# Issue order of the row-list gather and the place lookup in the first batch of the single-key path

A Trainium2 kernel in Tile, reviewed for correctness before it was run.

## The reference

~~~python
import numpy as np
import jax
import jax.numpy as jnp
def _softmax(x, axis=-1):
    return jax.nn.softmax(x, axis=axis)
def _gelu(x):
    return jax.nn.gelu(x, approximate=True)
def _silu(x):
    return jax.nn.silu(x)
def _sigmoid(x):
    return jax.nn.sigmoid(x)
def _layernorm(x, axis=-1, eps=1e-5):
    m = jnp.mean(x, axis=axis, keepdims=True)
    v = jnp.var(x, axis=axis, keepdims=True)
    return (x - m) / jnp.sqrt(v + eps)
def _scatter_add(tgt, idx, src, axis=0):
    return tgt.at[idx].add(src)
def _segment_sum(src, seg, n):
    return jax.ops.segment_sum(src, seg, n)
kernel_name = 'mk_adj_preln_d2_adj_512_86c548'
def setup_inputs(seed: int = 0):
    np.random.seed(seed)
    _w = jnp.asarray
    def _rec_inputs():
        import jax
        import jax.numpy as jnp
        _gk = jax.random.key(seed)
        x = -0.0003929 + 0.9999 * jax.random.normal(jax.random.fold_in(_gk, 1), (32, 512, 512), jnp.float32)
        _w = (1.0 + jnp.arange(512, dtype=jnp.float32)) ** -0.5
        _w = _w / _w.mean()
        _pij = jnp.clip(0.0078125 * _w[:, None] * _w[None, :], 0.0, 1.0)
        _a = jax.random.uniform(jax.random.fold_in(_gk, 2), (512, 512)) < _pij
        _a = jnp.logical_or(_a, jnp.eye(512, dtype=bool))
        _af = _a.astype(jnp.float32)
        _af = _af * jax.random.uniform(jax.random.fold_in(_gk, 3), (512, 512), jnp.float32, 0.05, 1)
        adj = _af
        return x, adj
    x, adj = _rec_inputs()
    def _L0_gnn_setup():
        import jax, jax.numpy as jnp
        import numpy as np
        B, N, D, O = (8, 4096, 512, 512)
        key = jax.random.key(seed)
        k1, k2, k3, k4 = jax.random.split(key, 4)
        x = jax.random.normal(k1, (B, N, D), dtype=jnp.float32)
        adj = jax.random.uniform(k2, (N, N), dtype=jnp.float32)
        weight = jax.random.normal(k3, (D, O), dtype=jnp.float32) * 0.02
        bias = jax.random.normal(k4, (O,), dtype=jnp.float32) * 0.02
        return {'x': x, 'adj': adj, 'weight': weight, 'bias': bias}
    _L0_gnn_all = _L0_gnn_setup()
    _L0_gnn_in = {k: v for k, v in _L0_gnn_all.items() if k in ('weight', 'bias', )}
    del _L0_gnn_all
    def _L1_gnn_setup():
        import jax, jax.numpy as jnp
        import numpy as np
        B, N, D, H = (4, 2048, 512, 8)
        HD = D // H
        key = jax.random.key(seed)
        ks = jax.random.split(key, 10)
        x = jax.random.normal(ks[0], (B, N, D), dtype=jnp.float32)
        adj = (jax.random.uniform(ks[1], (N, N)) < 0.1).astype(jnp.float32)
        s = 1.0 / np.sqrt(D)
        Wq = jax.random.normal(ks[2], (D, D), dtype=jnp.float32) * s
        Wk = jax.random.normal(ks[3], (D, D), dtype=jnp.float32) * s
        Wv = jax.random.normal(ks[4], (D, D), dtype=jnp.float32) * s
        Wo = jax.random.normal(ks[5], (D, D), dtype=jnp.float32) * s
        bq = jnp.zeros((D,), jnp.float32)
        bk = jnp.zeros((D,), jnp.float32)
        bv = jnp.zeros((D,), jnp.float32)
        bo = jnp.zeros((D,), jnp.float32)
        return {'x': x, 'adj': adj, 'Wq': Wq, 'bq': bq, 'Wk': Wk, 'bk': bk, 'Wv': Wv, 'bv': bv, 'Wo': Wo, 'bo': bo}
    _L1_gnn_all = _L1_gnn_setup()
    _L1_gnn_in = {k: v for k, v in _L1_gnn_all.items() if k in ('Wq', 'bq', 'Wk', 'bk', 'Wv', 'bv', 'Wo', 'bo', )}
    del _L1_gnn_all
    return {
        "x": x,
        "adj": adj,
        "L0_gnn_weight": _L0_gnn_in["weight"],
        "L0_gnn_bias": _L0_gnn_in["bias"],
        "L1_gnn_Wq": _L1_gnn_in["Wq"],
        "L1_gnn_bq": _L1_gnn_in["bq"],
        "L1_gnn_Wk": _L1_gnn_in["Wk"],
        "L1_gnn_bk": _L1_gnn_in["bk"],
        "L1_gnn_Wv": _L1_gnn_in["Wv"],
        "L1_gnn_bv": _L1_gnn_in["bv"],
        "L1_gnn_Wo": _L1_gnn_in["Wo"],
        "L1_gnn_bo": _L1_gnn_in["bo"],
    }
def reference(x, adj, L0_gnn_weight, L0_gnn_bias, L1_gnn_Wq, L1_gnn_bq, L1_gnn_Wk, L1_gnn_bk, L1_gnn_Wv, L1_gnn_bv, L1_gnn_Wo, L1_gnn_bo):
    import jax
    import jax.numpy as jnp
    def _L0_gnn_ref(x, adj, weight, bias):
        import jax, jax.numpy as jnp
        import numpy as np
        B, N, D, O = (8, 4096, 512, 512)
        y = jnp.einsum('nm,bmd->bnd', adj, x)
        out = jnp.einsum('bnd,do->bno', y, weight) + bias
        return out
    def _L1_gnn_ref(x, adj, Wq, bq, Wk, bk, Wv, bv, Wo, bo):
        import jax, jax.numpy as jnp
        import numpy as np
        B, N, D, H = (4, 2048, 512, 8)
        HD = D // H
        b, n, d = x.shape
        q = (x @ Wq + bq).reshape(b, n, H, HD)
        k = (x @ Wk + bk).reshape(b, n, H, HD)
        v = (x @ Wv + bv).reshape(b, n, H, HD)
        scores = jnp.einsum('bqhd,bkhd->bhqk', q, k) / jnp.sqrt(jnp.float32(HD))
        scores = scores + (1.0 - adj)[None, None, :, :] * -1000000000.0
        attn = jax.nn.softmax(scores, axis=-1)
        out = jnp.einsum('bhqk,bkhd->bqhd', attn, v).reshape(b, n, d)
        return out @ Wo + bo
    h = jnp.maximum(_layernorm(x, axis=-1), 0.0)
    x = x + _L0_gnn_ref(h, adj, L0_gnn_weight, L0_gnn_bias)
    h = jnp.maximum(_layernorm(x, axis=-1), 0.0)
    x = x + _L1_gnn_ref(h, adj, L1_gnn_Wq, L1_gnn_bq, L1_gnn_Wk, L1_gnn_bk, L1_gnn_Wv, L1_gnn_bv, L1_gnn_Wo, L1_gnn_bo)
    return x
~~~

## The kernel before

This version read memory that it had not written, or went out of bounds:

~~~text
RuntimeError: Attempt to read data for sbuf tensor listed_283 (id: 56) accessed memory that's uninitialized
~~~

~~~python
from contextlib import ExitStack
import concourse.bass as bass
import concourse.tile as tile
from concourse import mybir
from concourse.masks import make_identity
from concourse._compat import with_exitstack
F32 = mybir.dt.float32
I32 = mybir.dt.int32
U32 = mybir.dt.uint32
AF = mybir.ActivationFunctionType
ALU = mybir.AluOpType
AX = mybir.AxisListType
PSUM = bass.MemoryType.PSUM
DRAM = bass.MemoryType.DRAM
P = 128
HD = 64
EPS = 1e-5
NEG = 1e9
R = 3
@with_exitstack
def gnn_two_layers(ctx: ExitStack, tc: tile.TileContext, x, adj, w0, b0, wq, bq, wk, bk, wv, bv, wo, bo, out):
    nc = tc.nc
    B, N, D = x.shape
    C = N // P
    DC = D // P
    keep = ctx.enter_context(tc.tile_pool(name="keep", bufs=1))
    def big(name):
        return keep.tile([P, C, N], F32, name=name)
    xs, hs = [big(f"x{i}") for i in range(5)], [big(f"h0_{i}") for i in range(2)]
    adjT, yT, w0_s, sel = big("adjT"), big("yT"), big("w0_s"), big("sel")
    wv_s, wo_s = xs[3], xs[4]
    b0_r = keep.tile([P, D], F32, name="b0_r")
    used = keep.tile([P, C], F32, name="used")
    before = keep.tile([P, C], F32, name="before")
    idx = keep.tile([P, C, 8], U32, name="idx")
    flag = keep.tile([1, 1], I32, name="flag")
    ident = keep.tile([P, P], F32, name="ident")
    ones = keep.tile([P, P], F32, name="ones")
    mhalf = keep.tile([P, C], F32, name="mhalf")
    kept = dict(xs=xs, hs=hs, adjT=adjT, yT=yT, w0_s=w0_s, sel=sel, wv_s=wv_s, wo_s=wo_s, b0_r=b0_r, used=used,
                before=before, idx=idx, ident=ident, ones=ones, mhalf=mhalf)
    with ExitStack() as tmp, tc.manual_schedule():
        look = tmp.enter_context(tc.tile_pool(name="look", bufs=1))
        small = tmp.enter_context(tc.tile_pool(name="small0", bufs=4))
        ps_l = tmp.enter_context(tc.tile_pool(name="ps_l", bufs=1, space=PSUM))
        mask = look.tile([P, C, N], F32, name="mask")
        for c in range(C):
            nc.sync.dma_start(mask[:, c, :], adj[c * P:(c + 1) * P, :])
            nc.scalar.dma_start(xs[0][:, c, :], x[0, c * P:(c + 1) * P, :])
        make_identity(nc, ident)
        nc.gpsimd.memset(ones, 1.0)
        nc.gpsimd.memset(mhalf, -0.5)
        wt = [look.tile([P, DC, D], F32, name=f"wt{i}") for i in range(2)]
        bt = [look.tile([P, DC], F32, name=f"bt{i}") for i in range(2)]
        for t, v in zip(bt, (bq, bk)):
            nc.gpsimd.dma_start(t, v.rearrange("(c p) -> p c", p=P))
        nc.gpsimd.dma_start(b0_r, bass.AP(tensor=b0.tensor, offset=b0.offset, ap=[[0, P], [1, D]]))
        def load_w(eng, t, w):
            eng.dma_start(t, w.rearrange("(c p) o -> p c o", p=P))
        load_w(nc.scalar, wt[0], wq)
        load_w(nc.sync, wt[1], wk)
        load_w(nc.scalar, w0_s, w0)
        if B > 1:
            load_w(nc.sync, xs[1], x[1])
        load_w(nc.scalar, wv_s, wv)
        load_w(nc.sync, wo_s, wo)
        norms = [Norm(nc, small, mhalf, xs[0], hs[0], [0, 1]), Norm(nc, small, mhalf, xs[0], hs[0], [2, 3])]
        pts = [ps_l.tile([P, C, P], F32, name=f"pt{m}") for m in range(C)]
        for c in range(C):
            for m in range(C):
                nc.tensor.transpose(pts[m][:, c, :], mask[:, c, m * P:(m + 1) * P], ident)
            norms[c // 2].stats(c % 2)
            if c == 1:
                norms[0].power()
            if c == 2:
                norms[0].offset()
        norms[1].power()
        for i in range(2):
            norms[0].relu(i)
        for m in range(C):
            eng = (nc.scalar.copy, nc.scalar.copy, nc.vector.tensor_copy, nc.vector.tensor_copy)[m]
            eng(adjT[:, m, :], pts[m].rearrange("p c q -> p (c q)"))
        norms[1].offset()
        for i in range(2):
            norms[1].relu(i)
        sums = look.tile([P, 4], F32, name="sums")
        top = look.tile([P, C, 8], F32, name="top")
        for c in range(C):
            nc.vector.tensor_scalar(mask[:, c, :], mask[:, c, :], 1.0, NEG, op0=ALU.subtract, op1=ALU.mult)
            nc.vector.max(top[:, c, :], mask[:, c, :])
            nc.vector.tensor_scalar(sel[:, c, :], mask[:, c, :], top[:, c, 0:1], None, op0=ALU.is_equal)
        both = look.tile([P, N], F32, name="both")
        nc.vector.tensor_add(both, sel[:, 0, :], sel[:, 1, :])
        for c in range(2, C):
            nc.vector.tensor_add(both, both, sel[:, c, :])
        gap = look.tile([P, C], F32, name="gap")
        nc.vector.tensor_sub(gap, top[:, :, 0], top[:, :, 1])
        least = look.tile([P, 1], F32, name="least")
        nc.vector.tensor_reduce(least, gap, AX.X, ALU.min)
        for d in range(DC):
            ps = ps_l.tile([P, N], F32, name="mm", bufs=2)
            for m in range(C):
                nc.tensor.matmul(ps, hs[0][:, m, d * P:(d + 1) * P], adjT[:, m, :], start=(m == 0), stop=(m == C - 1))
            nc.scalar.copy(yT[:, d, :], ps)
            if d < 2:
                nc.scalar.activation(wt[d], wt[d], AF.Square, accum_out=sums[:, 2 * d:2 * d + 1])
            if d == 2:
                for i in range(2):
                    nc.scalar.activation(bt[i], bt[i], AF.Square, accum_out=sums[:, 2 * i + 1:2 * i + 2])
                few = ps_l.tile([P, 4, C], F32, name="few")
                for m in range(C):
                    nc.tensor.matmul(few[:, 0, m:m + 1], both[:, m * P:(m + 1) * P], ones[:, 0:1], start=True, stop=True)
                nc.vector.tensor_scalar_min(used, few[:, 0, :], 1.0)
                many = ps_l.tile([P, 4, C], F32, name="many")
                nc.tensor.matmul(many[:, 0, :], ones, used, start=True, stop=True)
                nc.tensor.matmul(many[:, 1, :], ones, sums, start=True, stop=True)
        rows = look.tile([P, 1], F32, name="rows")
        nc.vector.tensor_reduce(rows, many[:, 0, :], AX.X, ALU.add)
        nc.vector.tensor_scalar(rows, rows, float(R * P), None, op0=ALU.is_le)
        need = look.tile([P, 1], F32, name="need")
        nc.vector.tensor_reduce(need, many[:, 1, :], AX.X, ALU.add)
        nc.vector.tensor_scalar(need, need, 130.0, 1000.0, op0=ALU.mult, op1=ALU.add)
        sure = look.tile([P, 1], F32, name="sure")
        nc.vector.tensor_tensor(sure, least, need, ALU.is_gt)
        nc.vector.tensor_mul(sure, sure, rows)
        nc.tensor.matmul(few[0:1, 1, 0:1], sure, ones[:, 0:1], start=True, stop=True)
        nc.vector.tensor_copy(flag, few[0:1, 1, 0:1])
        nc.vector.memset(before[:, 0:1], 0.0)
        for m in range(1, C):
            nc.vector.tensor_add(before[:, m:m + 1], before[:, m - 1:m], many[:, 0, m - 1:m])
        for c in range(C):
            nc.vector.max_index(idx[:, c, :], top[:, c, :], mask[:, c, :])
    single = nc.values_load(flag[0:1, 0:1])
    with tc.If(single > P - 1) as cmp:
        single_path(tc, x, bv, bo, out, kept)
    with cmp.Else():
        general_path(tc, x, adj, wq, bq, wk, bk, bv, bo, out, kept)
class Norm:
    def __init__(self, nc, small, mhalf, src, dst, chunks):
        self.nc, self.small, self.mhalf = nc, small, mhalf
        self.src, self.dst, self.chunks = src, dst, chunks
        n = len(chunks)
        self.mv = small.tile([P, n, nc.vector.BN_AGGR_DIM], F32, name="mv")
        self.rstd = small.tile([P, n], F32, name="rstd")
        self.off = small.tile([P, n], F32, name="off")
    def stats(self, i):
        st = self.small.tile([P, self.nc.vector.BN_STATS_DIM], F32, name="st")
        self.nc.vector.bn_stats(st, self.src[:, self.chunks[i], :])
        self.nc.vector.bn_aggr(self.mv[:, i, :], st)
    def power(self):
        n = len(self.chunks)
        ve = self.small.tile([P, n], F32, name="ve")
        self.nc.vector.tensor_scalar_add(ve, self.mv[:, :, 1], EPS)
        self.nc.gpsimd.tensor_tensor(self.rstd, ve, self.mhalf[:, 0:n], ALU.pow)
    def offset(self):
        self.nc.vector.scalar_tensor_tensor(self.off, self.mv[:, :, 0], -1.0, self.rstd, op0=ALU.mult, op1=ALU.mult)
    def relu(self, i):
        c = self.chunks[i]
        self.nc.scalar.activation(self.dst[:, c, :], self.src[:, c, :], AF.Relu,
                                  bias=self.off[:, i:i + 1], scale=self.rstd[:, i:i + 1])
@with_exitstack
def single_path(ctx: ExitStack, tc: tile.TileContext, x, bv, bo, out, kept):
    nc = tc.nc
    B, N, D = x.shape
    C, DC = N // P, D // P
    HALF = N // 2
    xs, hs, adjT, yT, w0_s, sel, wv_s, wo_s, b0_r, used, before, idx, ident, ones, mhalf = (
        kept[k] for k in ("xs", "hs", "adjT", "yT", "w0_s", "sel", "wv_s", "wo_s", "b0_r", "used", "before", "idx",
                          "ident", "ones", "mhalf"))
    consts = ctx.enter_context(tc.tile_pool(name="consts", bufs=1))
    work = ctx.enter_context(tc.tile_pool(name="work", bufs=1))
    small = ctx.enter_context(tc.tile_pool(name="small", bufs=4))
    ps_m = ctx.enter_context(tc.tile_pool(name="ps_m", bufs=6, space=PSUM))
    ps_t = ctx.enter_context(tc.tile_pool(name="ps_t", bufs=2, space=PSUM))
    dram = ctx.enter_context(tc.tile_pool(name="dram", bufs=3, space=DRAM))
    X, H0 = {0: xs[0], 1: xs[1]}, {0: hs[0]}
    H0S, H1, HS, HC, HT, HTS, Z = {}, {}, {}, {}, {}, {}, {}
    def load_x(b):
        X[b] = xs[b % 5]
        for c in range(C):
            nc.sync.dma_start(X[b][:, c, :], x[b, c * P:(c + 1) * P, :])
    def blk(t, chunks, cols, half=HALF):
        return t[:, 2 * chunks:2 * chunks + 2, cols * half:(cols + 1) * half]
    def sum_a(s, t, i, half=HALF):
        a11, a12, a21, a22 = blk(t, 0, 0, half), blk(t, 1, 0, half), blk(t, 0, 1, half), blk(t, 1, 1, half)
        if i == 0:
            nc.vector.tensor_add(s[:, 0], a21, a22)
        elif i == 1:
            nc.vector.tensor_sub(s[:, 1], s[:, 0], a11)
        elif i == 2:
            nc.vector.tensor_sub(s[:, 2], a11, a21)
        else:
            nc.vector.tensor_sub(s[:, 3], a12, s[:, 1])
    def sum_b(s, t, i):
        b11, b12, b21, b22 = blk(t, 0, 0), blk(t, 0, 1), blk(t, 1, 0), blk(t, 1, 1)
        if i == 0:
            nc.vector.tensor_sub(s[:, 0], b12, b11)
        elif i == 1:
            nc.vector.tensor_sub(s[:, 1], b22, s[:, 0])
        elif i == 2:
            nc.vector.tensor_sub(s[:, 2], b22, b12)
        else:
            nc.vector.tensor_sub(s[:, 3], b21, s[:, 1])
    def product(a, sa, bt, sb, take, half=HALF):
        def gemm(bank, lhs, rhs, first):
            for m in range(half // P):
                for k in range(2):
                    nc.tensor.matmul(bank[:, m, :], lhs[:, k, m * P:(m + 1) * P], rhs[:, k, :],
                                     start=(first and m == 0 and k == 0), stop=(k == 1), skip_group_check=True)
        u, v, w = None, None, None
        for piece in ("p1", "p5", "u2", "c11", "c22", "c12", "c21"):
            if piece == "p1":
                u = bank = ps_m.tile([P, 2, HALF], F32, name="mm")
                gemm(u, blk(a, 0, 0, half), blk(bt, 0, 0), True)
            elif piece == "p5":
                v = bank = ps_m.tile([P, 2, HALF], F32, name="mm")
                gemm(v, sa[:, 0], sb[:, 0], True)
            elif piece == "u2":
                bank = u
                gemm(u, sa[:, 1], sb[:, 1], False)
            elif piece == "c11":
                w = bank = ps_m.tile([P, 2, HALF], F32, name="mm")
                gemm(w, blk(a, 1, 0, half), blk(bt, 1, 0), True)
            elif piece == "c22":
                bank = u
                gemm(u, sa[:, 2], sb[:, 2], False)
            elif piece == "c12":
                bank = v
                gemm(v, sa[:, 3], blk(bt, 1, 1), False)
            else:
                bank = u
                gemm(u, blk(a, 1, 1, half), sb[:, 3], False)
            meanwhile = yield
            for f in meanwhile or ():
                f()
            take(piece, bank)
    PLACE = {"p1": (0, 0), "p5": (1, 1), "u2": (0, 1), "c11": (0, 0), "c22": (1, 1), "c12": (0, 1), "c21": (1, 0)}
    def take_new(t):
        def take(piece, bank):
            dst = blk(t, *PLACE[piece])
            if piece in ("c11", "c22", "c12"):
                nc.vector.tensor_add(dst, bank, dst)
            else:
                nc.scalar.copy(dst, bank)
        return take
    def take_z(t, b):
        def take(piece, bank):
            i, k = PLACE[piece]
            cols = slice(k * HALF, (k + 1) * HALF)
            dst = t[:, i, cols]
            nc.vector.tensor_add(dst, bank[:, 0, :], dst if piece in ("c11", "c22", "c12") else cvo[:, cols])
            if piece in ("c12", "c21"):
                nc.sync.dma_start(Z[b][i * P:(i + 1) * P, :], t[:, i, :])
        return take
    def take_onto(t):
        def take(piece, bank):
            dst = blk(t, *PLACE[piece])
            nc.vector.tensor_add(dst, bank, dst)
        return take
    adjT_s, w0_t, wvo_t = (consts.tile([P, 4, 2, HALF], F32, name=n) for n in ("adjT_s", "w0_t", "wvo_t"))
    wvo = consts.tile([P, DC, D], F32, name="wvo")
    cvo = consts.tile([P, D], F32, name="cvo")
    bv_c = consts.tile([P, DC], F32, name="bv_c")
    listed = consts.tile([P, R], I32, name="listed")
    place = consts.tile([P, C], I32, name="place")
    pos = consts.tile([P, C], F32, name="pos")
    yTs = sel.rearrange("p c (a n) -> p c a n", a=2)
    wvT = work.tile([P, DC, D], F32, name="zs")
    def fold_weights():
        for j in range(DC):
            pt = ps_t.tile([P, DC, P], F32, name="pt")
            for i in range(DC):
                nc.tensor.transpose(pt[:, i, :], wv_s[:, i, j * P:(j + 1) * P], ident)
            nc.scalar.copy(wvT[:, j, :], pt.rearrange("p c q -> p (c q)"))
            if j % 2 == 1:
                for f in (yield) or ():
                    f()
        for i in range(DC):
            ps = ps_m.tile([P, D], F32, name="mm")
            for j in range(DC):
                nc.tensor.matmul(ps, wvT[:, j, i * P:(i + 1) * P], wo_s[:, j, :], start=(j == 0), stop=(j == DC - 1))
            for f in (yield) or ():
                f()
            nc.scalar.copy(wvo[:, i, :], ps)
        ps = ps_m.tile([P, D], F32, name="mm")
        nc.tensor.matmul(ps, ones, part, start=True, stop=True)
        for f in (yield) or ():
            f()
        nc.vector.tensor_add(cvo, ps, cvo)
    part = work.tile([P, D], F32, name="part")
    def bias_part(j):
        if j == 0:
            nc.vector.tensor_scalar_mul(part, wo_s[:, 0, :], bv_c[:, 0:1])
        else:
            nc.vector.scalar_tensor_tensor(part, wo_s[:, j, :], bv_c[:, j:j + 1], part, op0=ALU.mult, op1=ALU.add)
    num = ctx.enter_context(tc.tile_pool(name="num", bufs=1))
    upper = num.tile([P, P], F32, name="upper")
    number = num.tile([P, R, P], F32, name="number")
    row = num.tile([P, C], F32, name="row")
    hit = num.tile([P, 2, R, P], F32, name="hit")
    def number_rows():
        nc.gpsimd.affine_select(out=upper, in_=ones, compare_op=ALU.is_ge, fill=0.0, base=-1,
                                pattern=[[1, P]], channel_multiplier=-1)
        counts = ps_t.tile([P, DC, P], F32, name="pt")
        nc.tensor.matmul(counts[:, 0, :], ones, upper, start=True, stop=True)
        nc.tensor.matmul(counts[:, 1, 0:C], upper, used, start=True, stop=True)
        nc.tensor.matmul(counts[:, 2, 0:1], upper, ones[:, 0:1], start=True, stop=True)
        for r in range(R):
            nc.vector.tensor_scalar_add(number[:, r, :], counts[:, 0, :], float(r * P))
        nc.vector.tensor_add(pos, counts[:, 1, 0:C], before)
        for m in range(C):
            nc.vector.tensor_scalar_add(row[:, m:m + 1], counts[:, 2, 0:1], float(m * P))
        nc.vector.tensor_mul(row, row, used)
    def list_rows(m):
        nc.vector.tensor_scalar(hit[:, min(m, 1)], number, pos[:, m:m + 1], row[:, m:m + 1],
                                op0=ALU.is_equal, op1=ALU.mult)
        if m > 0:
            nc.vector.tensor_add(hit[:, 0], hit[:, 0], hit[:, 1])
    def end_list():
        found = ps_t.tile([P, DC, P], F32, name="pt")
        for r in range(R):
            nc.tensor.matmul(found[:, 0, r:r + 1], hit[:, 0, r, :], ones[:, 0:1], start=True, stop=True)
        nc.vector.tensor_copy(listed, found[:, 0, 0:R])
    def places():
        numbers = num.tile([P, C], I32, name="numbers")
        nc.vector.tensor_copy(numbers, pos)
        table = dram.tile([N, 1], I32, name="table", bufs=1)
        nc.gpsimd.dma_start(table.rearrange("(c p) o -> p (c o)", p=P), numbers)
        for c in range(C):
            nc.gpsimd.indirect_dma_start(
                out=place[:, c:c + 1], out_offset=None, in_=table,
                in_offset=bass.IndirectOffsetOnAxis(ap=idx[:, c, 0:1], axis=0))
    def norm(src, dst, chunks):
        return Norm(nc, small, mhalf, src, dst, chunks)
    def ln0(b):
        H0[b] = hs[b % 2]
        return norm(X[b], H0[b], range(C))
    def add_b0(b, c):
        nc.vector.tensor_add(X[b][:, c, :], X[b][:, c, :], b0_r)
    def h0_sum(b, i):
        if i == 0:
            H0S[b] = work.tile([P, 4, 2, HALF], F32, name="h0s")
        sum_a(H0S[b], H0[b], i)
    def yT_sum(b, i):
        sum_a(yTs, yT, i)
    def aggregate(b):
        return product(H0[b], H0S[b], adjT, adjT_s, take_new(yT))
    def layer0(b):
        return product(yT, yTs, w0_s, w0_t, take_onto(X[b]))
    def layer0_rows(b):
        for c in range(C):
            bank = ps_m.tile([P, D], F32, name="mm")
            for d in range(DC):
                nc.tensor.matmul(bank, yT[:, d, c * P:(c + 1) * P], w0_s[:, d, :], start=(d == 0), stop=(d == DC - 1))
            for f in (yield) or ():
                f()
            nc.vector.tensor_add(X[b][:, c, :], bank, X[b][:, c, :])
    def put_h(b, c):
        if c == 0:
            HS[b] = dram.tile([N, D], F32, name="hs")
        nc.sync.dma_start(HS[b].rearrange("(c p) d -> p c d", p=P)[:, c:c + 2, :], H1[b][:, c:c + 2, :])
    def get_h(b):
        HC[b] = work.tile([P, R, D], F32, name="hc")
        for r in range(R):
            nc.gpsimd.indirect_dma_start(
                out=HC[b][:, r, :], out_offset=None, in_=HS[b],
                in_offset=bass.IndirectOffsetOnAxis(ap=listed[:, r:r + 1], axis=0))
    def transpose_h(b, r):
        if r == 0:
            HT[b] = work.tile([P, DC, R * P], F32, name="hT")
        pt = ps_t.tile([P, DC, P], F32, name="pt")
        for d in range(DC):
            nc.tensor.transpose(pt[:, d, :], HC[b][:, r, d * P:(d + 1) * P], ident)
        nc.scalar.copy(HT[b][:, :, r * P:(r + 1) * P], pt)
    def hT_sum(b, i):
        if i == 0:
            HTS[b] = work.tile([P, 4, 2, P], F32, name="hTs")
        sum_a(HTS[b], HT[b], i, P)
    def layer1(b):
        Z[b] = dram.tile([R * P, D], F32, name="z")
        zs = work.tile([P, R, D], F32, name="zs")
        bank = ps_m.tile([P, 2, HALF], F32, name="mm")
        flat = bank.rearrange("p a n -> p (a n)")
        for d in range(DC):
            nc.tensor.matmul(flat, HT[b][:, d, 2 * P:3 * P], wvo[:, d, :], start=(d == 0), stop=(d == DC - 1))
            if d % 2 == 1:
                for f in (yield) or ():
                    f()
        nc.vector.tensor_add(zs[:, 2, :], flat, cvo)
        nc.sync.dma_start(Z[b][2 * P:3 * P, :], zs[:, 2, :])
        yield from product(HT[b], HTS[b], wvo, wvo_t, take_z(zs, b), P)
    def finish(b):
        for c in range(C):
            nc.gpsimd.indirect_dma_start(
                out=X[b][:, c, :], out_offset=None, in_=Z[b],
                in_offset=bass.IndirectOffsetOnAxis(ap=place[:, c:c + 1], axis=0), compute_op=ALU.add)
    def store(b):
        for c in range(C):
            nc.sync.dma_start(out[b, c * P:(c + 1) * P, :], X[b][:, c, :])
    def run(steps, work_by_step):
        if steps is None:
            for todo in work_by_step:
                for f in todo:
                    f()
            return
        next(steps)
        for todo in work_by_step:
            try:
                steps.send(todo)
            except StopIteration:
                return
    with tc.manual_schedule():
        nc.gpsimd.dma_start(bv_c, bv.rearrange("(c p) -> p c", p=P))
        nc.gpsimd.dma_start(cvo, bass.AP(tensor=bo.tensor, offset=bo.offset, ap=[[0, P], [1, D]]))
        for b in range(B + 2):
            todo = [[] for _ in range(23)]
            def put(batch, step, f, *args):
                if 0 <= batch < B:
                    todo[step].append(lambda: f(batch, *args))
            put(b - 2, 1, finish)
            put(b + 2, 2, load_x)
            for i in range(4 if b > 0 else 0):
                put(b + 1, i, h0_sum, i)
            for r in range(R):
                put(b - 1, 3 + r, transpose_h, r)
            for step, c in ((4, 0), (5, 1), (9, 2), (10, 3)):
                put(b + 1, step, add_b0, c)
            if b < B:
                H1[b] = work.tile([P, C, D], F32, name="h1")
                halves = [norm(X[b], H1[b], [0, 1]), norm(X[b], H1[b], [2, 3])]
            put(b, 6, lambda b: halves[0].stats(0))
            put(b, 6, lambda b: halves[0].stats(1))
            put(b, 6, lambda b: halves[0].power())
            put(b, 7, lambda b: halves[1].stats(0))
            put(b, 7, lambda b: halves[0].offset())
            put(b, 8, lambda b: halves[0].relu(0))
            put(b, 8, lambda b: halves[1].stats(1))
            put(b, 8, lambda b: halves[1].power())
            put(b, 9, lambda b: halves[0].relu(1))
            put(b, 9, put_h, 0)
            put(b, 9, lambda b: halves[1].offset())
            put(b, 10, lambda b: halves[1].relu(0))
            put(b, 10, lambda b: halves[1].relu(1))
            put(b, 11, put_h, 2)
            put(b - 2, 12, store)
            put(b, 13, get_h)
            for step, i in ((11, 0), (11, 1), (12, 2), (12, 3)):
                put(b - 1, step, hT_sum, i)
            for step, i in ((14, 0), (15, 1), (18, 2), (20, 3)):
                put(b + 1, step, yT_sum, i)
            ahead = []
            put(b + 2, 13, lambda b: ahead.append(ln0(b)))
            for step, c in ((13, 0), (14, 1), (15, 2), (16, 3)):
                put(b + 2, step, lambda b, c: ahead[0].stats(c), c)
            put(b + 2, 17, lambda b: ahead[0].power())
            put(b + 2, 18, lambda b: ahead[0].offset())
            for step, c in ((18, 0), (19, 1), (20, 2), (21, 3)):
                put(b + 2, step, lambda b, c: ahead[0].relu(c), c)
            if b == 0:
                first = [ln0(1)] if B > 1 else []
                for c in range(C):
                    put(0, c, add_b0, c)
                for step, i in ((0, 0), (0, 1), (0, 2), (1, 3)):
                    put(0, step, lambda b, i: sum_b(adjT_s, adjT, i), i)
                for step, c in ((1, 0), (1, 1), (2, 2), (2, 3)):
                    put(1, step, lambda b, c: first[0].stats(c), c)
                put(1, 2, lambda b: first[0].power())
                put(1, 3, lambda b: first[0].offset())
                for c in range(C):
                    put(1, 3, lambda b, c: first[0].relu(c), c)
                for step, i in ((3, 0), (7, 1), (8, 2), (9, 3)):
                    put(1, step, h0_sum, i)
                todo[3] += todo[4] + todo[5] + todo[6]
                put(0, 9, lambda b: number_rows())
                for m in range(C):
                    put(0, 10 + m, lambda b, m: list_rows(m), m)
                put(0, 13, lambda b: end_list())
                put(0, 14, lambda b: places())
                for step, i in ((15, 0), (16, 1), (16, 2), (17, 3)):
                    put(0, step, lambda b, i: sum_b(w0_t, w0_s, i), i)
                for j in range(DC):
                    put(0, 17 + j // 2, lambda b, j: bias_part(j), j)
                todo[20] += todo[21] + todo[22]
                run(layer0_rows(0), todo[0:4])
            else:
                run(layer0(b) if b < B else None, todo[0:7])
            run(aggregate(b + 1) if b + 1 < B else None, todo[7:14])
            if b == 0:
                run(fold_weights(), todo[14:21])
                for i in range(4):
                    sum_b(wvo_t, wvo, i)
            else:
                run(layer1(b - 1) if b - 1 < B else None, todo[14:23])
@with_exitstack
def general_path(ctx: ExitStack, tc: tile.TileContext, x, adj, wq, bq, wk, bk, bv, bo, out, kept):
    nc = tc.nc
    B, N, D = x.shape
    H = D // HD
    C = N // P
    DC = D // P
    assert N == 512 and D == 512 and DC == H // 2
    xs, hs, adjT, yT, w0_s, mask, wv_s, wo_s, b0_r, ident = (
        kept[k] for k in ("xs", "hs", "adjT", "yT", "w0_s", "sel", "wv_s", "wo_s", "b0_r", "ident"))
    consts = ctx.enter_context(tc.tile_pool(name="consts", bufs=1))
    work = ctx.enter_context(tc.tile_pool(name="work", bufs=2))
    small = ctx.enter_context(tc.tile_pool(name="small", bufs=5))
    ps_s = ctx.enter_context(tc.tile_pool(name="ps_s", bufs=4, space=PSUM))
    ps_t = ctx.enter_context(tc.tile_pool(name="ps_t", bufs=2, space=PSUM))
    ps_m = ctx.enter_context(tc.tile_pool(name="ps_m", bufs=2, space=PSUM))
    X = {}
    def load_x(b):
        X[b] = xs[b % 3]
        for c in range(C):
            nc.sync.dma_start(X[b][:, c, :], x[b, c * P:(c + 1) * P, :])
    def load_w(w, name):
        t = consts.tile([P, DC, D], F32, name=name)
        nc.sync.dma_start(t, w.rearrange("(c p) o -> p c o", p=P))
        return t
    def load_row(v, name):
        t = consts.tile([P, D], F32, name=name)
        nc.gpsimd.dma_start(t, bass.AP(tensor=v.tensor, offset=v.offset, ap=[[0, P], [1, D]]))
        return t
    def load_col(v, name):
        t = consts.tile([P, DC], F32, name=name)
        nc.gpsimd.dma_start(t, v.rearrange("(c p) -> p c", p=P))
        return t
    load_x(0)
    nc.scalar.dma_start(mask, adj.rearrange("(c p) m -> p c m", p=P))
    wq_s, bq_c = load_w(wq, "wq_s"), load_col(bq, "bq_c")
    wk_s, bk_c = load_w(wk, "wk_s"), load_col(bk, "bk_c")
    bv_r, bo_r = load_row(bv, "bv_r"), load_row(bo, "bo_r")
    mhalf = consts.tile([P, 1], F32, name="mhalf")
    nc.gpsimd.memset(mhalf, -0.5)
    for c in range(C):
        nc.vector.tensor_scalar(mask[:, c, :], mask[:, c, :], 1.0, NEG, op0=ALU.subtract, op1=ALU.mult)
    def norm_relu(src, dst):
        st = small.tile([P, nc.vector.BN_STATS_DIM], F32, name="st")
        nc.vector.bn_stats(st, src)
        mv = small.tile([P, nc.vector.BN_AGGR_DIM], F32, name="mv")
        nc.vector.bn_aggr(mv, st)
        ve = small.tile([P, 1], F32, name="ve")
        nc.vector.tensor_scalar_add(ve, mv[:, 1:2], EPS)
        rstd = small.tile([P, 1], F32, name="rstd")
        nc.gpsimd.tensor_tensor(rstd, ve, mhalf, ALU.pow)
        nc.vector.tensor_scalar(dst, src, mv[:, 0:1], 0.0, op0=ALU.subtract, op1=ALU.max)
        nc.scalar.activation(dst, dst, AF.Copy, scale=rstd)
    H0, YT, H1, H1T, Q, K, V, OT = {}, {}, {}, {}, {}, {}, {}, {}
    def ln0(b, c):
        if c == 0:
            H0[b] = hs[0]
        norm_relu(X[b][:, c, :], H0[b][:, c, :])
        nc.gpsimd.tensor_add(X[b][:, c, :], X[b][:, c, :], b0_r)
    def aggregate(b, d):
        if d == 0:
            YT[b] = hs[1]
        ps = ps_m.tile([P, N], F32, name="mm")
        for m in range(C):
            nc.tensor.matmul(ps, H0[b][:, m, d * P:(d + 1) * P], adjT[:, m, :], start=(m == 0), stop=(m == C - 1))
        nc.scalar.copy(YT[b][:, d, :], ps)
    def layer0(b, c):
        ps = ps_m.tile([P, D], F32, name="mm")
        for d in range(DC):
            nc.tensor.matmul(ps, YT[b][:, d, c * P:(c + 1) * P], w0_s[:, d, :], start=(d == 0), stop=(d == DC - 1))
        nc.vector.tensor_add(X[b][:, c, :], ps, X[b][:, c, :])
        H1[b, c] = work.tile([P, D], F32, name="h1", bufs=C)
        norm_relu(X[b][:, c, :], H1[b, c])
        nc.gpsimd.tensor_add(X[b][:, c, :], X[b][:, c, :], bo_r)
    def transpose_h(b, c):
        if c == 0:
            H1T[b] = hs[1]
        pt = ps_t.tile([P, DC, P], F32, name="pt")
        for d in range(DC):
            nc.tensor.transpose(pt[:, d, :], H1[b, c][:, d * P:(d + 1) * P], ident)
        nc.vector.tensor_copy(H1T[b][:, :, c * P:(c + 1) * P], pt)
    def query(b, o):
        if o == 0:
            Q[b] = work.tile([P, DC, N], F32, name="q")
        ps = ps_m.tile([P, N], F32, name="mm")
        for d in range(DC):
            nc.tensor.matmul(ps, wq_s[:, d, o * P:(o + 1) * P], H1T[b][:, d, :], start=(d == 0), stop=(d == DC - 1))
        nc.vector.tensor_scalar(Q[b][:, o, :], ps, bq_c[:, o:o + 1], HD ** -0.5, op0=ALU.add, op1=ALU.mult)
    def key(b, o):
        if o == 0:
            K[b] = work.tile([P, DC, N], F32, name="k")
        ps = ps_m.tile([P, N], F32, name="mm")
        for d in range(DC):
            nc.tensor.matmul(ps, wk_s[:, d, o * P:(o + 1) * P], H1T[b][:, d, :], start=(d == 0), stop=(d == DC - 1))
        nc.scalar.activation(K[b][:, o, :], ps, AF.Identity, bias=bk_c[:, o:o + 1])
    def value(b, c):
        if c == 0:
            V[b] = work.tile([P, C, D], F32, name="v")
        ps = ps_m.tile([P, D], F32, name="mm")
        for d in range(DC):
            nc.tensor.matmul(ps, H1T[b][:, d, c * P:(c + 1) * P], wv_s[:, d, :], start=(d == 0), stop=(d == DC - 1))
        nc.vector.tensor_add(V[b][:, c, :], ps, bv_r)
    E, PT = {}, {}
    STEPS = C * H // 4
    TILES = [(0, 0), (0, 1), (1, 0), (1, 1)]
    def where(g):
        b, r = divmod(g, STEPS)
        p, r = divmod(r, C // 2)
        return b, p, 2 * r
    def scores(g):
        b, p, c0 = where(g)
        tiles = []
        for dc, s in TILES:
            c, rows = c0 + dc, slice(s * HD, (s + 1) * HD)
            ps = ps_s.tile([P, N], F32, name="s")
            nc.tensor.matmul(ps, Q[b][rows, p, c * P:(c + 1) * P], K[b][rows, p, :], start=True, stop=True)
            tiles.append(ps)
        for (dc, s), ps in zip(TILES, tiles):
            e = work.tile([P, N], F32, name="e", bufs=7)
            nc.vector.tensor_add(e, ps, mask[:, c0 + dc, :])
            nmax = small.tile([P, 1], F32, name="nmax")
            nc.vector.tensor_reduce(nmax, e, AX.X, ALU.max, negate=True)
            rs = small.tile([P, 1], F32, name="rs")
            nc.scalar.activation(e, e, AF.Exp, bias=nmax, accum_out=rs)
            ri = small.tile([P, 1], F32, name="ri")
            nc.vector.reciprocal(ri, rs)
            nc.vector.tensor_scalar_mul(e, e, ri)
            E[g, dc, s] = e
    def transpose_p(g, dc, s):
        b, p, c0 = where(g)
        c = c0 + dc
        if c == 0:
            PT[b, p, s] = work.tile([P, C, N], F32, name="pT", bufs=2)
        e = E.pop((g, dc, s))
        pt = ps_t.tile([P, C, P], F32, name="pt")
        for k in range(C):
            nc.tensor.transpose(pt[:, k, :], e[:, k * P:(k + 1) * P], ident)
        nc.scalar.copy(PT[b, p, s][:, :, c * P:(c + 1) * P], pt)
    def attend(b, p):
        if p == 0:
            OT[b] = yT
        ps = ps_m.tile([P, N], F32, name="mm")
        for k in range(C):
            for s in range(2):
                h = 2 * p + s
                nc.tensor.matmul(ps[s * HD:(s + 1) * HD, :], V[b][:, k, h * HD:(h + 1) * HD], PT[b, p, s][:, k, :],
                                 start=(k == 0), stop=(k == C - 1))
        nc.scalar.copy(OT[b][:, p, :], ps)
    def project(b, c):
        ps = ps_m.tile([P, D], F32, name="mm")
        for d in range(DC):
            nc.tensor.matmul(ps, OT[b][:, d, c * P:(c + 1) * P], wo_s[:, d, :], start=(d == 0), stop=(d == DC - 1))
        nc.vector.tensor_add(X[b][:, c, :], ps, X[b][:, c, :])
        nc.sync.dma_start(out[b, c * P:(c + 1) * P, :], X[b][:, c, :])
    plan = {}
    def at(first, piece, ahead, n=4):
        for i in range(n):
            plan.setdefault(divmod(first + i, 4), []).append((piece, ahead, i))
    at(0, aggregate, 1)
    at(4, project, -1)
    at(8, lambda b, i: load_x(b), 2, n=1)
    at(8, layer0, 1)
    at(14, transpose_h, 1)
    at(18, query, 1)
    at(22, key, 1)
    at(26, value, 1)
    at(20, ln0, 2)
    for c in range(C):
        ln0(0, c)
    if B > 1:
        load_x(1)
    for piece in (aggregate, layer0, transpose_h, query, key, value):
        for i in range(4):
            piece(0, i)
    if B > 1:
        for c in range(C):
            ln0(1, c)
    for g in range(B * STEPS + STEPS):
        b, r = divmod(g, STEPS)
        if b < B:
            scores(g)
        for slot, tile_ in enumerate(TILES):
            done = g - 1
            if 0 <= done < B * STEPS:
                transpose_p(done, *tile_)
            for piece, ahead, i in plan.get((r, slot), ()):
                if (b < B and 0 <= b + ahead < B) or (b == B and ahead == -1):
                    piece(b + ahead, i)
        done = g - 1
        if 0 <= done < B * STEPS and done % (C // 2) == C // 2 - 1:
            attend(*where(done)[:2])
_INS = ["x", "adj", "L0_gnn_weight", "L0_gnn_bias", "L1_gnn_Wq", "L1_gnn_bq", "L1_gnn_Wk", "L1_gnn_bk",
        "L1_gnn_Wv", "L1_gnn_bv", "L1_gnn_Wo", "L1_gnn_bo"]
_OUTS = [((32, 512, 512), "float32")]
def kernel(**inputs):
    import numpy as _np
    import concourse.bacc as _bacc
    import concourse.tile as _tile
    from concourse import mybir as _mybir
    from concourse.bass_utils import run_bass_kernel_spmd as _run
    nc = _bacc.Bacc("TRN2", target_bir_lowering=False, num_devices=1)
    arrays, args = {}, []
    for name in _INS:
        a = _np.ascontiguousarray(inputs[name])
        arrays[f"in_{name}_dram"] = a
        args.append(nc.dram_tensor(f"in_{name}_dram", a.shape, _mybir.dt.from_np(a.dtype), kind="ExternalInput").ap())
    for i, (shape, dtype) in enumerate(_OUTS):
        dt = _mybir.dt.from_np(_np.dtype(dtype))
        args.append(nc.dram_tensor(f"out_{i}_dram", shape, dt, kind="ExternalOutput").ap())
    with _tile.TileContext(nc) as tc:
        gnn_two_layers(tc, *args)
    r = _run(nc, [arrays], core_ids=[0])
    got = tuple(r.results[0][f"out_{i}_dram"] for i in range(len(_OUTS)))
    return got[0]
~~~

## The change

The single-key path numbers the key rows in use, lists them in `listed`, gathers only those rows of `h1` from DRAM, and later adds the result back through `place`. In the first trip, the change issues the gather of batch 0 at step 16, after the list has been made. It issues the table write and the four `place` lookups at step 17, behind that gather on the GpSimd queue. Later batches keep the gather at step 13.

~~~diff
--- before.py
+++ after.py
@@ -442,9 +442,9 @@
             put(b, 10, lambda b: halves[1].relu(0))
             put(b, 10, lambda b: halves[1].relu(1))
             put(b, 11, put_h, 2)
             put(b - 2, 12, store)
-            put(b, 13, get_h)
+            put(b, 13 if b > 0 else 16, get_h)
             for step, i in ((11, 0), (11, 1), (12, 2), (12, 3)):
                 put(b - 1, step, hT_sum, i)
             for step, i in ((14, 0), (15, 1), (18, 2), (20, 3)):
                 put(b + 1, step, yT_sum, i)
@@ -474,9 +474,9 @@
                 put(0, 9, lambda b: number_rows())
                 for m in range(C):
                     put(0, 10 + m, lambda b, m: list_rows(m), m)
                 put(0, 13, lambda b: end_list())
-                put(0, 14, lambda b: places())
+                put(0, 17, lambda b: places())
                 for step, i in ((15, 0), (16, 1), (16, 2), (17, 3)):
                     put(0, step, lambda b, i: sum_b(w0_t, w0_s, i), i)
                 for j in range(DC):
                     put(0, 17 + j // 2, lambda b, j: bias_part(j), j)
~~~

## The check

The check is the build for the chip, then a run in the instruction-level simulator with its race detector on. The run must end, and the outputs must be finite and agree with the reference within bounds. The ways it can end:

A. it passes
B. a data race: two accesses to the same memory (SBUF, PSUM or DRAM) that nothing orders, a PSUM bank conflict among them
C. a semaphore race: a wait that different increments can meet, or an increment or clear that is not ordered with a wait and can change what the wait sees
D. deadlock or hang: instructions wait on each other for ever, whether the build finds the cycle, the simulator stops, or the run times out
E. NaN or inf turns up in an output or on the way
F. wrong values: finite, but they differ from the reference by more than the check allows
G. a read of memory that was never written or still holds another tile's data, or an access out of bounds
H. the build refuses the kernel: no space, an operand or instruction that the hardware rules do not allow, or a check of the builder such as low-precision accumulation
I. the chip stops the program with an error

## The review, before the run

**The list and its reader, first trip.** The old `put(b, 13, get_h)` was appended to `todo[13]` before `list_rows(3)` and `end_list`, so the gather was issued before `listed` had a writer. For b = 0, `todo[13]` now holds `ln0(2)`, `stats(0)`, `list_rows(3)`, `end_list`, in that order. `get_h` opens `todo[16]`. `nc.vector.tensor_copy(listed, found[:, 0, 0:R])` writes all three columns, so Tile has a real write-to-read edge. For b > 0, `listed` is long complete.

**Does every step run?** `run` drops leftover lists once the generator ends, so yields must match.
- `layer0_rows` has 4 yields for `todo[0:4]`.
- `aggregate` has 7 for `todo[7:14]`.
- `fold_weights` has 2 + 4 + 1 = 7 for `todo[14:21]`, and `todo[21]` and `todo[22]` are folded into 20.
- `layer1` has 2 + 7 = 9 for `todo[14:23]`.

Steps 16 and 17 fall at the first two `wvo` blocks and both run.

**Other inputs of the moved calls.** `HS[0]` is written by `put_h` at steps 9 and 11, all four chunks. `pos` comes from step 9. `table` receives all 512 entries before the four lookups, and `numbers` is full. `place` is first read by `finish(0)` in trip 2. `HC[0]` is read by `transpose_h` in trip 1 at steps 3 to 5, and the next `hc` write is step 13 of trip 1, so one slot suffices.

**GpSimd order.** Step 16 issues the gathers; step 17 issues `ahead[0].power()`, then the table write and lookups. `power` precedes `places` because its `put` comes earlier, and `offset` follows at 18. None of these waits on something later in the queue. The Trainium skill's "DMA: Bandwidth & Descriptors" says that sharing a queue does not order dependent DMAs. Here the `table` and `HS` dependencies go through tiles that Tile tracks.

**Indices.** `upper[p, j]` is 1 for j > p, so `counts[:, 1, c]` counts the earlier used rows of the chunk, and `before` adds the earlier chunks. `found[j, r]` sums `(number == pos) * row`. Unused rows carry 0, so each position gets its one used row, or 0 past the end. Integers stay at or below 511. The error on `listed` shows that these inputs took the single path, so at most 384 rows are used. `Z` writes all 384 rows.

**Early reads elsewhere in trip 0.** `todo[6]` is folded into `todo[3]`, before the last `layer0_rows` add. It reads only chunks 0 and 1, already added. `add_b0(1, …)` from steps 4 and 5 lands after the `relu` calls on `X[1]`. `h0_sum` 1, 2, 3 at steps 7, 8, 9 precede their products. `part` is done by step 18, before its matmul. `wv_s` and `wo_s` (`xs[3]`, `xs[4]`) are overwritten only by `load_x` in trips 1 and 2.

**PSUM.** 6 + 2 banks fill the eight. Each product opens with one `start` per 2 KiB bank; the second half finds its bits clear and overwrites. This fits the Trainium skill's "PSUM — Partial Sum Buffer", where the first flag clears a whole bank's bits. At most three `mm` banks are live. `counts`, `found` and the fold transposes each release `pt` promptly. The several `start=True` column writes in one bank accumulate nothing afterwards.

**Algebra and numerics.** S1 to S4 and T1 to T4 match the Winograd form with T4 negated, and the seven takes give C11, C22, C12 and C21 correctly. `take_z` adds `cvo` once per quadrant. Row 0 of `zs` is complete at `c12` and row 1 at `c21`, when each is stored.

**Space and slots.** No tile is added. `zs` passes from `wvT` to layer 1 only after the fold. At most three `Norm` objects are live against `bufs=4`.

**Least trust.** The chain `number_rows`, `list_rows`, `end_list`, `get_h`, `places`, `finish`: beyond the old stop at `listed`, no run shown has exercised it. By reading, its order and indices hold.

A 0.88, B 0.03, C 0.01, D 0.02, E 0.01, F 0.02, G 0.02, H 0.005, I 0.005

Forecast: A

## The result

The version passed the check.

## Why

**The list now has a writer before its reader.** The earlier run decides this point. It stopped with "Attempt to read data for sbuf tensor listed_283 (id: 56) accessed memory that's uninitialized". In the first trip, `put(b, 13, get_h)` put the gather into `todo[13]` ahead of `list_rows(3)` and `put(0, 13, lambda b: end_list())`. `listed` was therefore read before any instruction that writes it had been issued, and there was no producer to wait for.

With `put(b, 13 if b > 0 else 16, get_h)`, batch 0's gather opens `todo[16]`. All three columns have then been written by `nc.vector.tensor_copy(listed, found[:, 0, 0:R])`, and Tile has a write-to-read edge. Later trips can keep step 13 because `listed` was written in trip 0.

**Step 16 really runs.** `run` returns at `StopIteration` and drops any lists left over. `fold_weights` yields 2 + 4 + 1 = 7 times, which matches `todo[14:21]`. Steps 16 and 17 fall at the first two `wvo` blocks. The line `todo[20] += todo[21] + todo[22]` matters for the same reason: without it, `ahead[0].relu(3)` at step 21 would be lost. Chunk 3 of `hs[0]` would then still hold batch 0 when batch 2 is aggregated, and the values would be finite but wrong (not run).

**The gather's source and the lookup table.** `HS[0]` is filled by `put_h` at steps 9 and 11, and `table` is written before the four lookups that read it. These are dependent DMAs. The Trainium skill's "DMA: Bandwidth & Descriptors" says that a shared queue does not order such DMAs and that the completion semaphore does. Here `HS` and `table` are Tile tiles, so Tile supplies the waits. Plain DRAM tensors with no tracked edge would leave `table` with only queue order, and `HS`, which `put_h` writes from the Sync queue, without even that.

**The indices.** `upper` is 1 where the column exceeds the partition, so `counts[:, 1, c]` counts the earlier used rows of a chunk, and `before` adds the earlier chunks. `nc.vector.tensor_mul(row, row, used)` makes unused rows contribute 0 to the sum in `end_list`. Without that line, an unused row that shares a position with a used one would add its own number, and the gather could fetch another row or run past the last one (not run).

**The bias fold.** `bias_part` sits at `17 + j // 2`, so `part` is finished at step 18. Its matmul is issued between the lists of steps 19 and 20. Placed at step 20, `bias_part` would be issued after its reader, which is the same fault the earlier version had with `listed`.

**PSUM.** `start=(first and m == 0 and k == 0)` clears a bank's bits once. The Trainium skill's "PSUM — Partial Sum Buffer" says such a clear covers the whole bank. A start at every `m` would clear the bits of the finished half of `p1`, and `u2` would overwrite that half instead of adding (not run).

**What is not settled.** No run moves only one of the two calls. By reading, `places` needs `pos` and `idx`, both available at step 14, and it writes `table` itself, so its move looks unnecessary for correctness. The earlier stop at `listed` shows that these inputs take the single path, and the diff leaves the prologue alone. The Else path is therefore not run here.

## On a chip

Nothing shown ran on a chip, so speed and the real overlap of the gathers, table writes and accumulating `finish` DMAs stay open. The Trainium skill's "DMA: Bandwidth & Descriptors" says that only the full completion count shows that data has landed, and that an accumulating DMA can lose writes beside another access to the same bytes. By the code, the waits Tile generates cover these tiles, and the race detector raised no objection.

## The review in hindsight

The forecast was right. The deciding step was to write out the first trip's lists in the order of the `put` calls: "For b = 0, `todo[13]` now holds `ln0(2)`, `stats(0)`, `list_rows(3)`, `end_list`, in that order. `get_h` opens `todo[16]`." This explains the earlier error and shows that the new position comes after the writer. Counting the yields of each generator against its slice then showed that the moved calls are not dropped.

The review also placed its doubt well. It named the chain from `number_rows` to `finish` as not exercised beyond the old stop at `listed`, and it had checked the inputs and indices one by one.

Two small gaps remain. It did not ask whether moving `places` was needed at all; the inputs of `places` were ready at the old step. And "At most three `Norm` objects are live" was stated without a count. Trip 0 creates four (two `halves`, `first`, `ahead`), and the bound follows only from their steps: `first` ends in step 3's own entries, ahead of the folded lists in which `halves` begin, `halves` end at step 10, and `ahead` begins at step 13.

## What to carry to other kernels

When work is issued from numbered step lists, write out each list in the order of the calls that fill it, and check the first trip separately: a reader issued before its only writer has no producer to wait for. After moving an entry, count the yields of the generator that consumes the list, since a list past its end may be dropped silently. For a DMA that reads what another DMA wrote, look for a tracked tile or a completion wait, because sharing a queue does not order the two.
